# Two masked cross-attention layers with normalisation and a feed-forward block

A Trainium2 kernel in raw Bass, and a series of changes to it. Each change is traced through the code, then its result is given.

A preparation loop over four batches normalises the context, projects keys and values, and stores them as two images per batch in DRAM through `img0` and `img1`. The main loop then runs 16 tiles of 512 rows in a software pipeline: stage A of one tile (first attention layer, residual and norm) beside stage B of the tile before (second attention layer and feed-forward). Matrix products with weights use fp16 high and low parts, with PSUM banks shared as rings. The sync engine issues all printed DMAs. Each engine has its own instruction stream, and counters such as `pe_a`, `act_a` and `dve_a`, with targets computed by `Steps.upto`, order the engines against each other.

## The inputs

The reference program's inputs, by name, type and shape:

~~~text
x: float32 [4, 2048, 512]
ctx_1024: float32 [4, 154, 512]
mask_BxS2_bf1: bool [4, 154]
L0_xattn_Wq: float32 [512, 512]
L0_xattn_Wk: float32 [512, 512]
L0_xattn_Wv: float32 [512, 512]
L0_xattn_Wo: float32 [512, 512]
L0_xattn_g_q: float32 [512]
L0_xattn_g_c: float32 [512]
L0_xattn_g_out: float32 [512]
L1_xattn_W_q: float32 [512, 128]
L1_xattn_W_k: float32 [512, 128]
L1_xattn_W_v: float32 [512, 128]
L1_xattn_W_o: float32 [128, 512]
L1_xattn_w1: float32 [512, 512]
L1_xattn_b1: float32 [512]
L1_xattn_w2: float32 [512, 512]
L1_xattn_b2: float32 [512]
~~~

## The kernel

This version passes the check below. Parts that the changes do not touch are left out, as marked.

~~~python
from contextlib import ExitStack
import concourse.bass as bass
from concourse import mybir
F32 = mybir.dt.float32
F16 = mybir.dt.float16
U8 = mybir.dt.uint8
ALU = mybir.AluOpType
ACT = mybir.ActivationFunctionType
AX = mybir.AxisListType
P = 128
D = 512
C = D // P
B, S, SK = 4, 2048, 154
KM = 128
KR = SK - KM
KP = 32
KA = KM + KP
T = 512
SUB = T // P
NT = B * S // T
TPB = S // T
H0, D0 = 16, 32
# ... lines 23 to 25 left out
EPS = 1e-6
WS = 64.0
UNIT = 2 * SK
# ... lines 29 to 33 left out
    def __init__(self, names):
        self.names = names.split() if isinstance(names, str) else list(names)
        assert len(set(self.names)) == len(self.names)
        self.at = {n: i + 1 for i, n in enumerate(self.names)}
    def upto(self, turn, name):
        return turn * len(self.names) + self.at[name]
def nums(fmt, n):
    return [fmt.format(i) for i in range(n)]
def order_sc0():
    return [("s", 0), ("s", 1), ("v", 0), ("s", 2), ("v", 1), ("s", 3), ("v", 2), ("v", 3)]
PRE_ACT = Steps("sq sqr")
PRE_POOL = Steps("r")
PRE_PE = Steps("ta0 tb0 k0 k1 k2 k3 v0 vr0 ta1 tb1 kk v1 vr1")
PRE_DVE = Steps("masks ms sc0 cn0 ct0 sum0 mean0 ck0 cks0 k0_0 k0_1 k0_2 k0_3 kst0 v0 vr0 "
                "ct1 sum1 mean1 ck1 cks1 kk km kst1 v1 vr1")
PE_A = Steps(nums("xt{}", SUB) + nums("q{}", G0) + nums("m{}", 32) + ["mt"]
             + [n for k, g in order_sc0() for n in (nums(f"s{g}" + "{}", 4) + [f"r{g}"] if k == "s" else [f"v{g}"])]
             + ["dt"] + nums("rb{}", G0) + nums("y{}", SUB) + nums("x2t{}", SUB))
ACT_A = Steps(nums("sq{}", SUB) + nums("xh{}", SUB) + nums("qh{}", G0) + ["negm"]
# ... lines 53 to 55 left out
DVE_A = Steps(["ms"] + nums("xn{}", SUB) + nums("xl{}", SUB) + nums("ql{}", G0) + nums("mx{}", 32) + nums("o{}", G0)
              + ["dm", "dd", "dg", "rc"] + [n for m in range(G0) for n in (f"on{m}", f"ol{m}")]
              + nums("y{}", SUB) + ["msy"] + nums("x2_{}", SUB) + nums("x2l{}", SUB))
POOL_A = Steps(["r"] + nums("rr{}", G0) + ["ry"])
PE_B = Steps(["q"] + nums("m{}", 16) + ["mt"]
             + [n for g in range(G1) for n in nums(f"s{g}" + "{}", 4) + [f"r{g}", f"v{g}"]]
             + ["od0", "od1", "ot"] + nums("xo{}", C) + nums("h{}", C) + nums("f{}", C) + nums("t{}", SUB))
ACT_B = Steps(["qh", "negm"] + [n for g in range(G1) for n in nums(f"e{g}" + "{}", 4) + [f"er{g}", f"od{g}"]]
              + ["oh"] + nums("xh{}", C) + nums("h{}", C) + nums("t{}", SUB))
DVE_B = Steps(["ql"] + nums("mx{}", 16) + ["rc0", "on0", "rc1", "on1", "ol"]
              + ["xo0", "xo1", "xl0", "xo2", "xl1", "xo3", "xl2", "xl3"]
              + [n for f in range(C) for n in (f"hh{f}", f"hl{f}")] + nums("f{}", C))
POOL_B = Steps(nums("xb{}", C))
RING_A = nums("xt{}", SUB) + nums("q{}", G0) + nums("m{}", 32) + ["mt"] \
    + [n for k, g in order_sc0() if k == "s" for n in nums(f"s{g}" + "{}", 4) + [f"r{g}"]] \
    + ["dt"] + nums("rb{}", G0) + nums("y{}", SUB) + nums("x2t{}", SUB)
READER_A = {**{f"xt{s}": ("dve", f"xl{s}") for s in range(SUB)}, **{f"q{m}": ("dve", f"ql{m}") for m in range(G0)},
# ... lines 73 to 77 left out
RING_B = ["q"] + nums("m{}", 16) + ["mt"] + [n for g in range(G1) for n in nums(f"s{g}" + "{}", 4) + [f"r{g}"]] \
    + ["od0", "od1", "ot"] + nums("xo{}", C) + nums("h{}", C) + nums("f{}", C) + nums("t{}", SUB)
READER_B = {"q": ("dve", "ql"), **{f"m{n}": ("dve", f"mx{n}") for n in range(16)}, "mt": ("act", "negm"),
# ... lines 81 to 85 left out
NB_A, NB_B = 3, 2
QS0 = D0 ** -0.5 / WS
QS1 = D1 ** -0.5 / WS
def bank_before(ring, nbanks, unit):
    i = ring.index(unit)
    same = [j for j in range(len(ring)) if j % nbanks == i % nbanks]
    k = same.index(i)
    return (ring[same[k - 1]], 0) if k else (ring[same[-1]], 1)
def bank_a(unit):
    return RING_A.index(unit) % NB_A
def bank_b(unit):
    return RING_B.index(unit) % NB_B
def static_first(t):
    return isinstance(t, int) and t == 0
def batch_of(t):
    return t // TPB
def build(nc, x, ctxt, mask, mask_col, wq, wk, wv, wo, gq, gc, gout, wq1, wk1, wv1, wo1, w1t, b1, w2t, b2, out):
    stack = ExitStack()
    with stack:
        def sb(name, shape, dt=F32):
            return stack.enter_context(nc.sbuf_tensor(name, shape, dt))
        def sem(name):
            return stack.enter_context(nc.semaphore(name))
# ... lines 109 to 133 left out
        AT = sb("AT", [P, 2, C, T], F16)
# ... lines 135 to 146 left out
        XT = sb("XT", [P, C, T])
        XS = sb("XS", [P, 2, C, T], F16)
# ... lines 149 to 151 left out
        OD = sb("OD", [P, G1, T])
# ... lines 153 to 158 left out
        HS = sb("HS", [P, 2, C, T], F16)
# ... lines 160 to 171 left out
        WKV = Qst[:, :, :].rearrange("p (w q c) n -> p w q c n", w=2, q=2)
# ... lines 173 to 182 left out
        psum = [stack.enter_context(nc.psum_tensor(f"bank{i}", [P, T], F32)) for i in range(8)]
        ring_a, bank_o, bank_d, ring_b, bank_o1 = psum[0:3], psum[3], psum[4], psum[5:7], psum[7]
        image0 = nc.dram_tensor("image0", [B * P, IMG0 // 2], F32, kind="Internal").ap()
        image1 = nc.dram_tensor("image1", [B * P, IMG1 // 2], F32, kind="Internal").ap()
# ... lines 187 to 193 left out
        N_ZERO = 9 + 6 + 1 + 4 * G1 + 2
# ... lines 195 to 199 left out
        N_STACK = 12 * 16
        block = stack.enter_context(nc.Block())
        BIG = [(wk, gc_c, lambda q, c: WKV[:, 0, q, c, :]), (wv, gc_c, lambda q, c: WKV[:, 1, q, c, :]),
               (wq, gq_c, lambda q, c: WQ[:, q, c, :]), (wo, None, lambda q, c: WO[:, q, c, :]),
               (w1t, None, lambda q, c: W1[:, q, c, :]), (w2t, None, lambda q, c: W2[:, q, c, :])]
        SMALL = [(wk1, lambda q: WKV1[:, 0, q, :, :].rearrange("p c n -> p (c n)")),
                 (wv1, lambda q: WKV1[:, 1, q, :, :].rearrange("p c n -> p (c n)")),
                 (wq1, lambda q: WQ1[:, q, :, :].rearrange("p c n -> p (c n)")),
                 (wo1, lambda q: WO1[:, q, 0, :])]
        def started(e):
            e.wait_ge(image_out, 32 * B)
            e.wait_ge(weight_split, 4 * len(BIG) + len(SMALL))
        @block.sync
        def _(sp):
            for v, dst in ((gq, gq_c), (gc, gc_c), (b1, b1_c), (b2, b2_c)):
                sp.dma_start(dst[:, :], v).then_inc(vec_in, 16)
            sp.dma_start(gout_b[:, :], gout.rearrange("(a n) -> a n", a=1).to_broadcast([P, D])).then_inc(vec_in, 16)
            for i, (w, _) in enumerate(SMALL):
                src = w.rearrange("(c p) n -> p c n", p=P)
                dst = stage_small[:, i, :].rearrange("p (c n) -> p c n", c=src.shape[1])
                sp.dma_start(dst, src).then_inc(weights_in, 16)
            for i, (w, _, _) in enumerate(BIG):
                if i >= 2:
                    sp.wait_ge(weight_split, 4 * (i - 1) + len(SMALL))
                    sp.wait_ge(stage_in[i % 2], 16 * (i // 2))
                sp.dma_start(stage[i % 2][:, :, :], w.rearrange("(c p) n -> p c n", p=P)).then_inc(stage_in[i % 2], 16)
            sp.wait_ge(pre_zero, N_ZERO)
            def value(v):
                return v if isinstance(v, int) else sp.to_reg(v)
            with sp.Fori(0, B) as b:
                arrived = value(128 * b)
                sp.wait_ge(pre_dve, b * len(PRE_DVE.names))
                sp.wait_ge(ctx_in, arrived)
                sp.dma_start(crow[:, 0, :], ctxt[bass.ds(b * SK, KM), :]).then_inc(ctx_in, 16)
                sp.dma_start(crow[0:KR, 1, :], ctxt[bass.ds(b * SK + KM, KR), :]).then_inc(ctx_in, 16)
                sp.dma_start(mrow_u8[:, :], mask[bass.ds(b, 1), :].to_broadcast([P, SK])).then_inc(ctx_in, 16)
                sp.dma_start(mcol_u8[:, :], mask_col[bass.ds(b * SK, KM), :]).then_inc(ctx_in, 16)
                for j in range(4):
                    sp.dma_start(mrem_u8[32 * j:32 * j + KR, :],
                                 mask_col[bass.ds(b * SK + KM, KR), :]).then_inc(ctx_in, 16)
                sp.wait_ge(pre_dve, PRE_DVE.upto(b, "vr0"))
                sp.dma_start(image0[bass.ds(b * P, P), :], img0[:, :].bitcast(F32)).then_inc(image_out, 16)
                sp.wait_ge(pre_dve, PRE_DVE.upto(b, "vr1"))
                sp.dma_start(image1[bass.ds(b * P, P), :], img1[:, :].bitcast(F32)).then_inc(image_out, 16)
            started(sp)
            def step(a, b_, x_next):
                one_a, stack_a = (value(16 * a), value(N_STACK * a)) if a is not None else (None, None)
                one_b, stack_b = (value(16 * b_), value(N_STACK * b_)) if b_ is not None else (None, None)
                if b_ is not None:
                    if not static_first(b_):
                        sp.wait_ge(pe_b, PE_B.upto(b_ - 1, "v1"))
                        sp.wait_ge(kv1_in, one_b)
                    sp.dma_start(img1[:, :].bitcast(F32), image1[bass.ds(batch_of(b_) * P, P), :]).then_inc(kv1_in, 16)
                if a is not None:
                    if not static_first(a):
                        sp.wait_ge(pe_a, PE_A.upto(a - 1, "v3"))
                        sp.wait_ge(kv0_in, one_a)
                    sp.dma_start(img0[:, :].bitcast(F32), image0[bass.ds(batch_of(a) * P, P), :]).then_inc(kv0_in, 16)
                if b_ is not None:
                    if not static_first(b_):
                        sp.wait_ge(pe_b, PE_B.upto(b_ - 1, "r1"))
                        sp.wait_ge(stack1_in, stack_b)
                    sp.wait_ge(dve_b, DVE_B.upto(b_, "ql"))
                    sp.wait_ge(act_b, ACT_B.upto(b_, "qh"))
                    for piece, part in enumerate((0, 0, 1)):
                        for j in range(4):
                            sp.dma_start(Q1st[32 * piece:32 * piece + 32, j, :],
                                         Q1s[32 * j:32 * j + 32, part, :]).then_inc(stack1_in, 16)
                if a is not None:
                    if not static_first(a):
                        sp.wait_ge(pe_a, PE_A.upto(a - 1, "r3"))
                        sp.wait_ge(stack0_in, stack_a)
                    sp.wait_ge(act_a, ACT_A.upto(a, "qh3"))
                    sp.wait_ge(dve_a, DVE_A.upto(a, "ql3"))
                    for piece, part in enumerate((0, 0, 1)):
                        for j in range(4):
                            sp.dma_start(Qst[32 * piece:32 * piece + 32, j::4, :],
                                         Qs[32 * j:32 * j + 32, part, :, :]).then_inc(stack0_in, 16)
                if b_ is not None:
                    sp.wait_ge(act_b, ACT_B.upto(b_, "negm"))
                    if not static_first(b_):
                        sp.wait_ge(max1_in, one_b)
                    sp.dma_start(Q1st[96:98, :, :], negm1[:, :]).then_inc(max1_in, 16)
                if a is not None:
                    sp.wait_ge(act_a, ACT_A.upto(a, "negm"))
                    if not static_first(a):
                        sp.wait_ge(max0_in, one_a)
                    sp.dma_start(Qst[96:97, :, :], negm[:, :]).then_inc(max0_in, 16)
                if b_ is not None:
                    for s in range(SUB):
                        sp.wait_ge(act_b, ACT_B.upto(b_, f"t{s}"))
                        sp.dma_start(out[bass.ds(b_ * T + s * P, P), :], outb[:, s % 2, :]).then_inc(out_done[s % 2], 16)
                if x_next is not None:
                    arrived, read = value(16 * x_next), value(DVE_A.upto(a, "y3"))
                    sp.wait_ge(x_in, arrived)
                    sp.wait_ge(dve_a, read)
                    load_x(x_next)
            def load_x(t):
                sp.dma_start(xin[:, :, :], x[bass.ds(t * T, T), :].rearrange("(s p) d -> p s d", p=P)).then_inc(x_in, 16)
            load_x(0)
            step(0, None, 1)
            step(1, 0, 2)
            with sp.Fori(1, NT - 2) as i:
                step(i + 1, i, i + 2)
            step(NT - 1, NT - 2, None)
            step(None, NT - 1, None)
            for k in range(2):
                sp.wait_ge(out_done[k], 2 * 16 * NT)
        @block.gpsimd
        def _(pool):
            pool.memset(ident[:, :], 0.0).then_inc(const_ready, 1)
            pool.memset(quad[:, :], 0.0).then_inc(const_ready, 1)
            pool.memset(par[:, :], 0.0).then_inc(const_ready, 1)
            pool.memset(sel[:, :], 0.0).then_inc(const_ready, 1)
            pool.memset(mhalf[:, :], -0.5).then_inc(const_ready, 1)
            pool.memset(one[:, :], 1.0).then_inc(const_ready, 1)
            pool.memset(K1st, 0.0).then_inc(const_ready, 1)
            pool.wait_ge(const_ready, 7)
            pool.affine_select(out=ident[:, :], in_=ident[:, :], compare_op=ALU.not_equal, fill=1.0, base=0,
                               pattern=[[-1, P]], channel_multiplier=1).then_inc(const_ready, 1)
            pool.affine_select(out=sel[:, :], in_=sel[:, :], compare_op=ALU.is_gt, fill=1.0, base=0,
                               pattern=[[D1, H1]], channel_multiplier=-1).then_inc(const_ready, 1)
            pool.affine_select(out=quad[:, :], in_=quad[:, :], compare_op=ALU.is_gt, fill=1.0, base=0,
                               pattern=[[32, 4]], channel_multiplier=-1).then_inc(const_ready, 1)
            pool.wait_ge(const_ready, 10)
            pool.affine_select(out=sel[:, :], in_=sel[:, :], compare_op=ALU.is_gt, fill=0.0, base=D1,
                               pattern=[[D1, H1]], channel_multiplier=-1).then_inc(const_ready, 1)
            pool.affine_select(out=quad[:, :], in_=quad[:, :], compare_op=ALU.is_gt, fill=0.0, base=32,
                               pattern=[[32, 4]], channel_multiplier=-1).then_inc(const_ready, 1)
            pool.wait_ge(const_ready, 12)
            with pool.Fori(0, B) as b:
                pool.wait_ge(pre_dve, PRE_DVE.upto(b, "ms"))
                pool.tensor_tensor(rsc[:, :], msc[:, :], mhalf[:, 0:2], ALU.pow).then_inc(pre_pool, 1)
            started(pool)
            def norm_x(a):
                pool.wait_ge(dve_a, DVE_A.upto(a, "ms"))
                pool.tensor_tensor(r1[:, :], ms[:, :], mhalf[:, :], ALU.pow).then_inc(pool_a, 1)
            def spread(a, m):
                if m == 0:
                    pool.wait_ge(dve_a, DVE_A.upto(a, "rc"))
                if m >= 2:
                    pool.wait_ge(pe_a, PE_A.upto(a, f"rb{m - 2}"))
# ... lines 342 to 345 left out
            def norm_y(a):
                pool.wait_ge(dve_a, DVE_A.upto(a, "msy"))
                pool.tensor_tensor(ry[:, :], msy[:, :], mhalf[:, :], ALU.pow).then_inc(pool_a, 1)
            def add_b2(b_, m):
                pool.wait_ge(dve_b, DVE_B.upto(b_, f"xl{m}"))
                pool.tensor_tensor(XT[:, m, :], XT[:, m, :], b2_c[:, m:m + 1].to_broadcast([P, T]), ALU.add).then_inc(pool_b, 1)
            def step(a, b_):
                if a is not None:
                    norm_x(a)
                if b_ is not None:
                    for m in range(C):
                        add_b2(b_, m)
                if a is not None:
                    for m in range(G0):
                        spread(a, m)
                    norm_y(a)
# ... lines 362 to 367 left out
        def _(act):
            act.wait_ge(weights_in, 16 * len(SMALL))
            for i, (_, dst) in enumerate(SMALL):
                act.activation(dst(0), stage_small[:, i, :], ACT.Copy, scale=WS).then_inc(weight_hi, 1)
# ... lines 372 to 380 left out
            with act.Fori(0, B) as b:
                act.wait_ge(ctx_in, 128 * b + 128)
                act.activation(junk[:, :], crow[:, 0, :], ACT.Square, accum_out=ssc[:, 0:1]).then_inc(pre_act, 1)
                act.activation(junk2[0:KP, :], crow[0:KP, 1, :], ACT.Square, accum_out=ssc[0:KP, 1:2]).then_inc(pre_act, 1)
            started(act)
            def norm_x(a):
                act.wait_ge(x_in, 16 * a + 16)
                for s in range(SUB):
                    if s >= 2:
# ... lines 390 to 392 left out
            def x_hi(a, s):
                act.wait_ge(pe_a, PE_A.upto(a, f"xt{s}"))
                act.activation(AT[:, 0, :, s * P:(s + 1) * P], ring_a[bank_a(f"xt{s}")][:, :].rearrange(
                    "p (c q) -> p c q", c=C), ACT.Copy).then_inc(act_a, 1)
            def q_hi(a, m):
                act.wait_ge(pe_a, PE_A.upto(a, f"q{m}"))
                if m == 0 and not static_first(a):
                    act.wait_ge(stack0_in, N_STACK * a)
                act.activation(Qs[:, 0, m, :], ring_a[bank_a(f"q{m}")][:, :], ACT.Copy,
                               scale=QS0).then_inc(act_a, 1)
            def neg_max(a):
                act.wait_ge(pe_a, PE_A.upto(a, "mt"))
                if not static_first(a):
                    act.wait_ge(max0_in, 16 * a)
                act.activation(negm[:, :], ring_a[bank_a("mt")][0:H0, :], ACT.Copy, scale=-1.0).then_inc(act_a, 1)
            def exps(a, g):
                for j in range(5):
                    unit = f"s{g}{j}" if j < 4 else f"r{g}"
                    act.wait_ge(pe_a, PE_A.upto(a, unit))
                    act.activation(Pr[:, 5 * (g % 2) + j, :], ring_a[bank_a(unit)][:, :], ACT.Exp).then_inc(act_a, 1)
            def den(a):
                act.wait_ge(pe_a, PE_A.upto(a, "v3"))
                act.activation(Dsb[:, :], bank_d[:, :], ACT.Copy).then_inc(act_a, 1)
            def o_hi(a, m):
                act.wait_ge(dve_a, DVE_A.upto(a, f"on{m}"))
                act.activation(AT[:, 0, m, :], Ou[:, m, :], ACT.Copy).then_inc(act_a, 1)
            def y_sq(a, s):
                act.wait_ge(dve_a, DVE_A.upto(a, f"y{s}"))
                if s >= 2:
                    act.wait_ge(act_a, ACT_A.upto(a, f"sqy{s - 2}"))
                act.activation(junk[:, :] if s % 2 else junk2[:, :], ybuf[:, s, :], ACT.Square,
                               accum_out=ssy[:, s:s + 1]).then_inc(act_a, 1)
            def x2_evac(a, s):
                act.wait_ge(pe_a, PE_A.upto(a, f"x2t{s}"))
                src = ring_a[bank_a(f"x2t{s}")][:, :].rearrange("p (c q) -> p c q", c=C)
                act.activation(XT[:, :, s * P:(s + 1) * P], src, ACT.Copy).then_inc(act_a, 1)
                act.activation(XS[:, 0, :, s * P:(s + 1) * P], src, ACT.Copy).then_inc(act_a, 1)
            def q1_hi(b_):
                act.wait_ge(pe_b, PE_B.upto(b_, "q"))
                if not static_first(b_):
                    act.wait_ge(stack1_in, N_STACK * b_)
                act.activation(Q1s[:, 0, :], ring_b[bank_b("q")][:, :], ACT.Copy, scale=QS1).then_inc(act_b, 1)
            def neg_max1(b_):
                act.wait_ge(pe_b, PE_B.upto(b_, "mt"))
                if not static_first(b_):
                    act.wait_ge(max1_in, 16 * b_)
                act.activation(negm1[:, :], ring_b[bank_b("mt")][0:H1, :], ACT.Copy, scale=-1.0).then_inc(act_b, 1)
            def exps1(b_, g):
                for j in range(5):
                    unit = f"s{g}{j}" if j < 4 else f"r{g}"
                    act.wait_ge(pe_b, PE_B.upto(b_, unit))
                    act.activation(P1[:, j, :], ring_b[bank_b(unit)][:, :], ACT.Exp).then_inc(act_b, 1)
            def od(b_, g):
                act.wait_ge(pe_b, PE_B.upto(b_, f"v{g}"))
                act.activation(OD[:, g, :], bank_o1[:, :], ACT.Copy).then_inc(act_b, 1)
            def o1_hi(b_):
                act.wait_ge(pe_b, PE_B.upto(b_, "ot"))
                act.activation(O1s[:, 0, :], ring_b[bank_b("ot")][:, :], ACT.Copy).then_inc(act_b, 1)
            def x_split(b_, m):
                act.wait_ge(dve_b, DVE_B.upto(b_, f"xo{m}"))
                act.activation(XS[:, 0, m, :], XT[:, m, :], ACT.Copy).then_inc(act_b, 1)
            def hidden(b_, f):
                act.wait_ge(pe_b, PE_B.upto(b_, f"h{f}"))
                if f >= 2:
                    act.wait_ge(dve_b, DVE_B.upto(b_, f"hl{f - 2}"))
                act.activation(Ht[:, f % 2, :], ring_b[bank_b(f"h{f}")][:, :], ACT.Relu, bias=b1_c[:, f:f + 1],
                               scale=1.0 / WS).then_inc(act_b, 1)
            def out_copy(b_, s):
                act.wait_ge(pe_b, PE_B.upto(b_, f"t{s}"))
                if s >= 2 or not static_first(b_):
                    act.wait_ge(out_done[s % 2], 16 * (2 * b_ + s // 2))
                act.activation(outb[:, s % 2, :], ring_b[bank_b(f"t{s}")][:, :], ACT.Copy).then_inc(act_b, 1)
            def step(a, b_):
                A, Bq = a is not None, b_ is not None
                if A: norm_x(a)
                if Bq: q1_hi(b_)
                if A:
                    for s in range(SUB):
                        x_hi(a, s)
                    for m in range(G0):
                        q_hi(a, m)
                if Bq:
                    neg_max1(b_)
                    exps1(b_, 0)
                    od(b_, 0)
                    exps1(b_, 1)
                    od(b_, 1)
                    o1_hi(b_)
                    for m in range(C):
                        x_split(b_, m)
                    hidden(b_, 0)
                    hidden(b_, 1)
                if A: neg_max(a)
                if Bq:
                    hidden(b_, 2)
                    hidden(b_, 3)
                if A:
                    for g in range(G0):
                        exps(a, g)
                    den(a)
                    for m in range(G0):
                        o_hi(a, m)
                if Bq:
                    for s in range(SUB):
                        out_copy(b_, s)
                if A:
                    for s in range(SUB):
                        y_sq(a, s)
                    for s in range(SUB):
                        x2_evac(a, s)
            step(0, None)
            step(1, 0)
            with act.Fori(1, NT - 1) as i:
                step(i + 1, i)
            step(None, NT - 1)
        @block.vector
        def _(dve):
            zeroed = [(img0[:, :].bitcast(F32), 0.0), (img1[:, K1_ST:].bitcast(F32), 0.0), (crow[:, 1, :], 0.0),
                      (cn[:, 1, :], 0.0), (mrem_u8[:, :], 0), (inv[0], 1.0), (inv[1], 0.0), (ssc[:, :], 1.0),
                      (valid[:, :], 0.0)]
            for ap, v in zeroed:
                dve.memset(ap, v).then_inc(pre_zero, 1)
            dve.wait_ge(pre_zero, len(zeroed))
            later = [(Kst[96:97, :, :], 1.0), (inv[1][:, SK:KA], 1.0)] \
                + [(valid[32 * j:32 * j + KR, :], 1.0) for j in range(4)]
            for ap, v in later:
                dve.memset(ap, v).then_inc(pre_zero, 1)
            dve.wait_ge(pre_zero, len(zeroed) + len(later))
            dve.memset(V1[:, :, D1:2 * D1], 1.0).then_inc(pre_zero, 1)
            for g in range(G1):
                for j in range(4):
                    dve.tensor_copy(V1r[32 * j:32 * j + 32, g, 32 * j + D1:32 * j + 2 * D1],
                                    valid[32 * j:32 * j + 32, :].to_broadcast([32, D1])).then_inc(pre_zero, 1)
            dve.wait_ge(const_ready, 12)
            dve.tensor_copy(K1st[96:98, :, :].rearrange("p (j a) k -> p j a k", a=2),
                            ident[96:98, 96:98].unsqueeze(1).unsqueeze(3).to_broadcast([2, 4, 2, KA])).then_inc(pre_zero, 1)
            dve.tensor_reduce(par[:, :], sel[:, :].rearrange("p (j a) -> p a j", a=2), AX.X, ALU.add).then_inc(pre_zero, 1)
            for i, (_, dst) in enumerate(SMALL):
                dve.wait_ge(weight_hi, i + 1)
                dve.scalar_tensor_tensor(dst(1), stage_small[:, i, :], WS, dst(0), ALU.mult, ALU.subtract).then_inc(weight_split, 1)
            dve.wait_ge(vec_in, 16 * 5)
            done_g = 0
            for i, (_, g, dst) in enumerate(BIG):
                if g is not None:
                    dve.wait_ge(stage_in[i % 2], 16 * (i // 2 + 1))
                    for c in range(C):
                        dve.tensor_scalar(stage[i % 2][:, c, :], stage[i % 2][:, c, :], g[:, c:c + 1], None,
                                          ALU.mult).then_inc(weight_g, 1)
                for c in range(C):
                    dve.wait_ge(weight_hi, len(SMALL) + 4 * i + c + 1)
                    dve.scalar_tensor_tensor(dst(1, c), stage[i % 2][:, c, :], WS, dst(0, c), ALU.mult,
                                             ALU.subtract).then_inc(weight_split, 1)
            with dve.Fori(0, B) as b:
                def done(name):
                    dve.wait_ge(pre_dve, PRE_DVE.upto(b, name))
                dve.wait_ge(ctx_in, 128 * b + 128)
                dve.wait_ge(image_out, 32 * b)
                dve.tensor_copy(mcol[:, :], mcol_u8[:, :])
                dve.tensor_copy(mrem[:, :], mrem_u8[:, :])
                dve.tensor_scalar(inv[0][:, 0:SK], mrow_u8[:, :], -1.0, 1.0, ALU.mult, ALU.add).then_inc(pre_dve, 1)
                dve.wait_ge(pre_act, PRE_ACT.upto(b, "sqr"))
                dve.tensor_scalar(msc[:, :], ssc[:, :], 1.0 / D, EPS, ALU.mult, ALU.add).then_inc(pre_dve, 1)
                dve.wait_ge(pre_pool, PRE_POOL.upto(b, "r"))
                dve.tensor_tensor(scl[:, 0:1], rsc[:, 0:1], mcol[:, :], ALU.mult)
                dve.tensor_tensor(scl[:, 1:2], rsc[:, 1:2], mrem[:, :], ALU.mult).then_inc(pre_dve, 1)
                done("sc0")
                dve.tensor_scalar(cn[:, 0, :], crow[:, 0, :], scl[:, 0:1], None, ALU.mult)
                dve.tensor_scalar(cn[0:KP, 1, :], crow[0:KP, 1, :], scl[0:KP, 1:2], None, ALU.mult).then_inc(pre_dve, 1)
                for layer in range(2):
                    L = str(layer)
                    dve.wait_ge(pre_pe, PRE_PE.upto(b, "tb" + L))
                    dve.tensor_copy(cT[:, :, 0:KM], psum[0][:, :].rearrange("p (c k) -> p c k", c=C))
                    dve.tensor_copy(cT[:, :, KM:KA], psum[1][:, 0:C * KP].rearrange("p (c k) -> p c k", c=C)).then_inc(pre_dve, 1)
                    done("ct" + L)
                    dve.tensor_reduce(csum[:, :], cT, AX.X, ALU.add)
                    dve.tensor_reduce(cnt[:, :], inv[layer][:, 0:SK], AX.X, ALU.add).then_inc(pre_dve, 1)
                    done("sum" + L)
                    dve.tensor_scalar(cntv[:, :], cnt[:, :], -1.0, float(SK), ALU.mult, ALU.add).then_inc(pre_tmp, 1)
                    dve.wait_ge(pre_tmp, 6 * b + 3 * layer + 1)
                    dve.tensor_scalar(cntm[:, :], cntv[:, :], 1.0, None, ALU.max).then_inc(pre_tmp, 1)
                    dve.wait_ge(pre_tmp, 6 * b + 3 * layer + 2)
                    dve.reciprocal(cntr[:, :], cntm[:, :]).then_inc(pre_tmp, 1)
                    dve.wait_ge(pre_tmp, 6 * b + 3 * layer + 3)
                    dve.tensor_scalar(mean[:, :], csum[:, :], cntr[:, :], None, ALU.mult).then_inc(pre_dve, 1)
                    done("mean" + L)
                    for c in range(C):
                        ins = dve.scalar_tensor_tensor(ck32[:, c, :], inv[layer], mean[:, c:c + 1], cT[:, c, :],
                                                       ALU.mult, ALU.add)
                    dve.tensor_copy(cvs[:, 0, :, :], cT).then_inc(pre_dve, 1)
                    done("ck" + L)
                    dve.tensor_copy(cks[:, 0, :, :], ck32)
                    dve.tensor_tensor(cvs[:, 1, :, :], cT, cvs[:, 0, :, :], ALU.subtract).then_inc(pre_tmp2, 1)
                    dve.wait_ge(pre_tmp2, 2 * b + layer + 1)
                    dve.tensor_tensor(cks[:, 1, :, :], ck32, cks[:, 0, :, :], ALU.subtract).then_inc(pre_dve, 1)
                    if layer == 0:
                        for m in range(G0):
# ... lines 589 to 591 left out
                            dve.scalar_tensor_tensor(KTs[:, 1, m, :], psum[2 + m][:, 0:KA], 1.0 / WS, KTs[:, 0, m, :],
                                                     ALU.mult, ALU.subtract).then_inc(pre_dve, 1)
                        done("k0_3")
                        for j in range(4):
# ... lines 596 to 598 left out
                            ins = dve.tensor_copy(Kblk[32 * j:32 * j + 32, :, j * SK:(j + 1) * SK],
                                                  KTs[32 * j:32 * j + 32, 0, :, 0:SK])
                        ins.then_inc(pre_dve, 1)
                        dve.wait_ge(pre_pe, PRE_PE.upto(b, "v0"))
                        dve.tensor_copy(E0[:, 0:3 * 33 + 1:33], mcol[:, :].to_broadcast([P, 4]))
                        dve.tensor_scalar(E0r[:, 4:8], quad[:, :], mrem[:, :], None, ALU.mult)
                        dve.tensor_scalar(V0, psum[6][:, :], 1.0 / WS, None, ALU.mult).then_inc(pre_dve, 1)
                        dve.wait_ge(pre_pe, PRE_PE.upto(b, "vr0"))
                        for j in range(4):
                            q = slice(32 * j, 32 * j + 32)
                            ins = dve.tensor_scalar(V0r[q, :, 32 * j:32 * j + 32], psum[7][q, 0:G0 * D0].rearrange(
                                "p (m d) -> p m d", m=G0), 1.0 / WS, None, ALU.mult)
                        ins.then_inc(pre_dve, 1)
                    else:
                        dve.wait_ge(pre_pe, PRE_PE.upto(b, "kk"))
                        dve.tensor_scalar(KTs[:, 0, 0, :], psum[2][:, 0:KA], 1.0 / WS, None, ALU.mult).then_inc(pre_kt, 1)
                        dve.wait_ge(pre_kt, 5 * b + 5)
                        dve.scalar_tensor_tensor(KTs[:, 1, 0, :], psum[2][:, 0:KA], 1.0 / WS, KTs[:, 0, 0, :],
                                                 ALU.mult, ALU.subtract).then_inc(pre_dve, 1)
                        done("kk")
                        for a in range(2):
                            ins = dve.tensor_scalar(KTs[:, :, 1 + a, :], KTs[:, :, 0, :], par[:, a:a + 1], None, ALU.mult)
                        ins.then_inc(pre_dve, 1)
                        done("km")
                        for j in range(4):
# ... lines 624 to 626 left out
                        for h in range(H1):
                            ins = dve.tensor_scalar(K1blk[:, h * SK:(h + 1) * SK], KTs[:, 0, 0, 0:SK], sel[:, h:h + 1],
                                                    None, ALU.mult)
                        ins.then_inc(pre_dve, 1)
                        dve.wait_ge(pre_pe, PRE_PE.upto(b, "v1"))
                        dve.tensor_scalar(V1[:, :, 0:D1], psum[6][:, 0:H1 * D1].rearrange("p (h d) -> p h d", h=H1),
                                          1.0 / WS, None, ALU.mult).then_inc(pre_dve, 1)
                        dve.wait_ge(pre_pe, PRE_PE.upto(b, "vr1"))
                        for j in range(4):
                            q = slice(32 * j, 32 * j + 32)
                            ins = dve.tensor_scalar(V1r[q, :, 32 * j:32 * j + D1], psum[7][q, 0:G1 * D1].rearrange(
                                "p (g d) -> p g d", g=G1), 1.0 / WS, None, ALU.mult)
                        ins.then_inc(pre_dve, 1)
            started(dve)
            def norm_x(a, s):
                if s == 0:
                    dve.wait_ge(act_a, ACT_A.upto(a, "sq3"))
                    dve.tensor_scalar(ms[:, :], ss[:, :], 1.0 / D, EPS, ALU.mult, ALU.add).then_inc(dve_a, 1)
                    dve.wait_ge(pool_a, POOL_A.upto(a, "r"))
                if s >= 2:
                    dve.wait_ge(pe_a, PE_A.upto(a, f"xt{s - 2}"))
                dve.tensor_scalar(xn[:, s % 2, :], xin[:, s, :], r1[:, s:s + 1], None, ALU.mult).then_inc(dve_a, 1)
            def x_lo(a, s):
                dve.wait_ge(act_a, ACT_A.upto(a, f"xh{s}"))
                q = slice(s * P, (s + 1) * P)
                dve.tensor_tensor(AT[:, 1, :, q], ring_a[bank_a(f"xt{s}")][:, :].rearrange("p (c q) -> p c q", c=C),
                                  AT[:, 0, :, q], ALU.subtract).then_inc(dve_a, 1)
            def q_lo(a, m):
                dve.wait_ge(act_a, ACT_A.upto(a, f"qh{m}"))
                if m == 0 and not static_first(a):
                    dve.wait_ge(stack0_in, N_STACK * a)
                dve.scalar_tensor_tensor(Qs[:, 1, m, :], ring_a[bank_a(f"q{m}")][:, :], QS0, Qs[:, 0, m, :],
                                         ALU.mult, ALU.subtract).then_inc(dve_a, 1)
            def maxima(a, n):
                s, m, half = n // 8, n % 8 // 2, n % 2
                dve.wait_ge(pe_a, PE_A.upto(a, f"m{n}"))
                dve.tensor_reduce(mx[:, s, 4 * m + 2 * half:4 * m + 2 * half + 2],
                                  ring_a[bank_a(f"m{n}")][:, 0:UNIT].rearrange("p (h k) -> p h k", h=2),
                                  AX.X, ALU.max).then_inc(dve_a, 1)
            def o_evac(a, m):
                dve.wait_ge(pe_a, PE_A.upto(a, f"v{m}"))
                dve.tensor_copy(Ou[:, m, :], bank_o[:, :]).then_inc(dve_a, 1)
            def den(a):
# ... lines 670 to 674 left out
                dve.tensor_copy(dst, main).then_inc(dve_a, 1)
                dve.wait_ge(dve_a, DVE_A.upto(a, "dm"))
                dve.tensor_tensor(rq[:, :, :].rearrange("p s (m j) -> p s m j", m=4), rest, dst, ALU.add).then_inc(dve_a, 1)
                dve.wait_ge(dve_a, DVE_A.upto(a, "dd"))
                dve.tensor_scalar(dq[:, :, :], rq[:, :, :], 1e-30, None, ALU.max).then_inc(dve_a, 1)
                dve.wait_ge(dve_a, DVE_A.upto(a, "dg"))
                dve.reciprocal(rq[:, :, :], dq[:, :, :]).then_inc(dve_a, 1)
            def o_norm(a, m):
                dve.wait_ge(pe_a, PE_A.upto(a, f"rb{m}"))
                if m == 0:
                    dve.wait_ge(dve_a, DVE_A.upto(a, "o3"))
                dve.tensor_tensor(Ou[:, m, :], ring_a[bank_a(f"rb{m}")][:, :], Ou[:, m, :], ALU.mult).then_inc(dve_a, 1)
            def o_lo(a, m):
                dve.wait_ge(act_a, ACT_A.upto(a, f"oh{m}"))
                dve.tensor_tensor(AT[:, 1, m, :], Ou[:, m, :], AT[:, 0, m, :], ALU.subtract).then_inc(dve_a, 1)
            def residual_y(a, s):
                dve.wait_ge(pe_a, PE_A.upto(a, f"y{s}"))
                dve.scalar_tensor_tensor(ybuf[:, s, :], ring_a[bank_a(f"y{s}")][:, :], 1.0 / WS, xin[:, s, :],
                                         ALU.mult, ALU.add).then_inc(dve_a, 1)
            def norm_y(a, s):
                if s == 0:
                    dve.wait_ge(act_a, ACT_A.upto(a, "sqy3"))
                    dve.tensor_scalar(msy[:, :], ssy[:, :], 1.0 / D, EPS, ALU.mult, ALU.add).then_inc(dve_a, 1)
                    dve.wait_ge(pool_a, POOL_A.upto(a, "ry"))
                dve.scalar_tensor_tensor(ybuf[:, s, :], ybuf[:, s, :], ry[:, s:s + 1], gout_b[:, :], ALU.mult,
                                         ALU.mult).then_inc(dve_a, 1)
            def x2_lo(a, s):
                dve.wait_ge(act_a, ACT_A.upto(a, f"x2h{s}"))
                q = slice(s * P, (s + 1) * P)
                dve.tensor_tensor(XS[:, 1, :, q], ring_a[bank_a(f"x2t{s}")][:, :].rearrange("p (c q) -> p c q", c=C),
                                  XS[:, 0, :, q], ALU.subtract).then_inc(dve_a, 1)
            def q1_lo(b_):
                dve.wait_ge(act_b, ACT_B.upto(b_, "qh"))
                if not static_first(b_):
                    dve.wait_ge(stack1_in, N_STACK * b_)
                dve.scalar_tensor_tensor(Q1s[:, 1, :], ring_b[bank_b("q")][:, :], QS1, Q1s[:, 0, :],
                                         ALU.mult, ALU.subtract).then_inc(dve_b, 1)
            def maxima1(b_, n):
                s, j = n // 4, n % 4
                dve.wait_ge(pe_b, PE_B.upto(b_, f"m{n}"))
                dve.tensor_reduce(mx1[:, s, j::4], ring_b[bank_b(f"m{n}")][:, 0:UNIT].rearrange("p (h k) -> p h k", h=2),
                                  AX.X, ALU.max).then_inc(dve_b, 1)
# ... lines 717 to 724 left out
            def o1_lo(b_):
                dve.wait_ge(act_b, ACT_B.upto(b_, "oh"))
                dve.tensor_tensor(O1s[:, 1, :], ring_b[bank_b("ot")][:, :], O1s[:, 0, :], ALU.subtract).then_inc(dve_b, 1)
            def residual_x(b_, m):
                dve.wait_ge(pe_b, PE_B.upto(b_, f"xo{m}"))
                dve.scalar_tensor_tensor(XT[:, m, :], ring_b[bank_b(f"xo{m}")][:, :], 1.0 / WS, XT[:, m, :],
                                         ALU.mult, ALU.add).then_inc(dve_b, 1)
            def x_split(b_, m):
                dve.wait_ge(act_b, ACT_B.upto(b_, f"xh{m}"))
                dve.tensor_tensor(XS[:, 1, m, :], XT[:, m, :], XS[:, 0, m, :], ALU.subtract).then_inc(dve_b, 1)
            def hidden(b_, f):
                dve.wait_ge(act_b, ACT_B.upto(b_, f"h{f}"))
                dve.tensor_copy(HS[:, 0, f, :], Ht[:, f % 2, :]).then_inc(dve_b, 1)
                dve.wait_ge(dve_b, DVE_B.upto(b_, f"hh{f}"))
                dve.tensor_tensor(HS[:, 1, f, :], Ht[:, f % 2, :], HS[:, 0, f, :], ALU.subtract).then_inc(dve_b, 1)
            def residual_out(b_, m):
                dve.wait_ge(pe_b, PE_B.upto(b_, f"f{m}"))
                dve.wait_ge(pool_b, POOL_B.upto(b_, f"xb{m}"))
                dve.scalar_tensor_tensor(XT[:, m, :], ring_b[bank_b(f"f{m}")][:, :], 1.0 / WS, XT[:, m, :],
                                         ALU.mult, ALU.add).then_inc(dve_b, 1)
            def step(a, b_):
                A, Bq = a is not None, b_ is not None
# ... lines 747 to 811 left out
        def _(pe):
            PASSES = ((0, 0), (1, 0), (0, 1))
            def split_matmul(dst, lhs, rhs, chunks):
# ... lines 815 to 819 left out
                return ins
            pe.wait_ge(const_ready, 8)
            pe.wait_ge(weight_split, 4 * 2 + len(SMALL))
            with pe.Fori(0, B) as b:
                for layer in range(2):
                    L = str(layer)
                    src = cn if layer == 0 else crow
                    if layer == 0:
                        pe.wait_ge(pre_dve, PRE_DVE.upto(b, "cn0"))
                    else:
                        pe.wait_ge(pre_dve, PRE_DVE.upto(b, "vr0"))
                    for c in range(C):
                        ins = pe.transpose(psum[0][:, c * P:(c + 1) * P], src[:, 0, c * P:(c + 1) * P], ident[:, :])
# ... lines 833 to 836 left out
                    ins.then_inc(pre_pe, 1)
                    pe.wait_ge(pre_dve, PRE_DVE.upto(b, "cks" + L))
                    if layer == 0:
                        for m in range(G0):
# ... lines 841 to 868 left out
            def free_a(a, unit):
                wait_bank(RING_A, NB_A, READER_A, {"act": act_a, "dve": dve_a}, {"act": ACT_A, "dve": DVE_A}, a, unit)
                return ring_a[bank_a(unit)]
            def free_b(b_, unit):
                wait_bank(RING_B, NB_B, READER_B, {"act": act_b, "dve": dve_b}, {"act": ACT_B, "dve": DVE_B}, b_, unit)
                return ring_b[bank_b(unit)]
# ... lines 875 to 955 left out
            def query1(b_):
                bank = free_b(b_, "q")
                pe.wait_ge(dve_a, DVE_A.upto(b_, "x2l3"))
                split_matmul(bank[:, :], lambda p, c: WQ1[:, p, c, :], lambda q, c: XS[:, q, c, :], C).then_inc(pe_b, 1)
# ... lines 960 to 1038 left out
                def maxima(lo, hi):
                    if A:
                        for n in range(lo, hi):
                            max_unit(a, n)
# ... lines 1043 to 1108 left out
def kernel(x, ctx_1024, mask_BxS2_bf1, L0_xattn_Wq, L0_xattn_Wk, L0_xattn_Wv, L0_xattn_Wo, L0_xattn_g_q,
# ... lines 1110 to 1114 left out
    def by_chunk(v):
        return np.asarray(v).reshape(C, P).T
# ... lines 1117 to 1126 left out
    aps = {n: nc.dram_tensor(n, a.shape, mybir.dt.from_np(a.dtype), kind="ExternalInput").ap()
           for n, a in arrays.items()}
    out = nc.dram_tensor("out", (B * S, D), F32, kind="ExternalOutput").ap()
# ... lines 1130 to 1133 left out
~~~

## The check

Each version is built for the chip and then run in the instruction-level simulator with its race detector on. The run must end, and the outputs must be finite and agree with the reference within bounds. A version can fail by a data race (a PSUM bank conflict among them), a semaphore race, a deadlock, NaN or inf, wrong values, a read of memory that it has not written, or a refusal by the build. The simulator fills memory that was never written with NaN and refuses most reads of bytes that still belong to an earlier tile.

## Change 1, to the kernel above

This one passes the check and is taken as given; a later change starts from it.

~~~diff
--- before.py
+++ after.py
@@ -224,12 +224,7 @@
                     sp.wait_ge(stage_in[i % 2], 16 * (i // 2))
                 sp.dma_start(stage[i % 2][:, :, :], w.rearrange("(c p) n -> p c n", p=P)).then_inc(stage_in[i % 2], 16)
             sp.wait_ge(pre_zero, N_ZERO)
-            def value(v):
-                return v if isinstance(v, int) else sp.to_reg(v)
-            with sp.Fori(0, B) as b:
-                arrived = value(128 * b)
-                sp.wait_ge(pre_dve, b * len(PRE_DVE.names))
-                sp.wait_ge(ctx_in, arrived)
+            def load_context(b):
                 sp.dma_start(crow[:, 0, :], ctxt[bass.ds(b * SK, KM), :]).then_inc(ctx_in, 16)
                 sp.dma_start(crow[0:KR, 1, :], ctxt[bass.ds(b * SK + KM, KR), :]).then_inc(ctx_in, 16)
                 sp.dma_start(mrow_u8[:, :], mask[bass.ds(b, 1), :].to_broadcast([P, SK])).then_inc(ctx_in, 16)
@@ -237,28 +232,30 @@
                 for j in range(4):
                     sp.dma_start(mrem_u8[32 * j:32 * j + KR, :],
                                  mask_col[bass.ds(b * SK + KM, KR), :]).then_inc(ctx_in, 16)
+            def store_images(b):
                 sp.wait_ge(pre_dve, PRE_DVE.upto(b, "vr0"))
                 sp.dma_start(image0[bass.ds(b * P, P), :], img0[:, :].bitcast(F32)).then_inc(image_out, 16)
                 sp.wait_ge(pre_dve, PRE_DVE.upto(b, "vr1"))
                 sp.dma_start(image1[bass.ds(b * P, P), :], img1[:, :].bitcast(F32)).then_inc(image_out, 16)
+            load_context(0)
+            with sp.Fori(0, B - 1) as b:
+                store_images(b)
+                sp.wait_ge(image_out, 32 * b + 32)
+                load_context(b + 1)
+            store_images(B - 1)
             started(sp)
             def step(a, b_, x_next):
-                one_a, stack_a = (value(16 * a), value(N_STACK * a)) if a is not None else (None, None)
-                one_b, stack_b = (value(16 * b_), value(N_STACK * b_)) if b_ is not None else (None, None)
                 if b_ is not None:
                     if not static_first(b_):
                         sp.wait_ge(pe_b, PE_B.upto(b_ - 1, "v1"))
-                        sp.wait_ge(kv1_in, one_b)
                     sp.dma_start(img1[:, :].bitcast(F32), image1[bass.ds(batch_of(b_) * P, P), :]).then_inc(kv1_in, 16)
                 if a is not None:
                     if not static_first(a):
                         sp.wait_ge(pe_a, PE_A.upto(a - 1, "v3"))
-                        sp.wait_ge(kv0_in, one_a)
                     sp.dma_start(img0[:, :].bitcast(F32), image0[bass.ds(batch_of(a) * P, P), :]).then_inc(kv0_in, 16)
                 if b_ is not None:
                     if not static_first(b_):
                         sp.wait_ge(pe_b, PE_B.upto(b_ - 1, "r1"))
-                        sp.wait_ge(stack1_in, stack_b)
                     sp.wait_ge(dve_b, DVE_B.upto(b_, "ql"))
                     sp.wait_ge(act_b, ACT_B.upto(b_, "qh"))
                     for piece, part in enumerate((0, 0, 1)):
@@ -268,7 +265,6 @@
                 if a is not None:
                     if not static_first(a):
                         sp.wait_ge(pe_a, PE_A.upto(a - 1, "r3"))
-                        sp.wait_ge(stack0_in, stack_a)
                     sp.wait_ge(act_a, ACT_A.upto(a, "qh3"))
                     sp.wait_ge(dve_a, DVE_A.upto(a, "ql3"))
                     for piece, part in enumerate((0, 0, 1)):
@@ -277,24 +273,23 @@
                                          Qs[32 * j:32 * j + 32, part, :, :]).then_inc(stack0_in, 16)
                 if b_ is not None:
                     sp.wait_ge(act_b, ACT_B.upto(b_, "negm"))
-                    if not static_first(b_):
-                        sp.wait_ge(max1_in, one_b)
                     sp.dma_start(Q1st[96:98, :, :], negm1[:, :]).then_inc(max1_in, 16)
                 if a is not None:
                     sp.wait_ge(act_a, ACT_A.upto(a, "negm"))
                     if not static_first(a):
-                        sp.wait_ge(max0_in, one_a)
+                        sp.wait_ge(max0_in, 16 * a)
                     sp.dma_start(Qst[96:97, :, :], negm[:, :]).then_inc(max0_in, 16)
                 if b_ is not None:
                     for s in range(SUB):
                         sp.wait_ge(act_b, ACT_B.upto(b_, f"t{s}"))
                         sp.dma_start(out[bass.ds(b_ * T + s * P, P), :], outb[:, s % 2, :]).then_inc(out_done[s % 2], 16)
                 if x_next is not None:
-                    arrived, read = value(16 * x_next), value(DVE_A.upto(a, "y3"))
-                    sp.wait_ge(x_in, arrived)
-                    sp.wait_ge(dve_a, read)
+                    if a is not None:
+                        sp.wait_ge(dve_a, DVE_A.upto(a, "y3"))
                     load_x(x_next)
             def load_x(t):
+                if not static_first(t):
+                    sp.wait_ge(x_in, 16 * t)
                 sp.dma_start(xin[:, :, :], x[bass.ds(t * T, T), :].rearrange("(s p) d -> p s d", p=P)).then_inc(x_in, 16)
             load_x(0)
             step(0, None, 1)
@@ -546,7 +541,6 @@
                 def done(name):
                     dve.wait_ge(pre_dve, PRE_DVE.upto(b, name))
                 dve.wait_ge(ctx_in, 128 * b + 128)
-                dve.wait_ge(image_out, 32 * b)
                 dve.tensor_copy(mcol[:, :], mcol_u8[:, :])
                 dve.tensor_copy(mrem[:, :], mrem_u8[:, :])
                 dve.tensor_scalar(inv[0][:, 0:SK], mrow_u8[:, :], -1.0, 1.0, ALU.mult, ALU.add).then_inc(pre_dve, 1)
~~~

## Change 2, on top of change 1

~~~diff
--- before.py
+++ after.py
@@ -276,20 +276,15 @@
                     sp.dma_start(Q1st[96:98, :, :], negm1[:, :]).then_inc(max1_in, 16)
                 if a is not None:
                     sp.wait_ge(act_a, ACT_A.upto(a, "negm"))
-                    if not static_first(a):
-                        sp.wait_ge(max0_in, 16 * a)
                     sp.dma_start(Qst[96:97, :, :], negm[:, :]).then_inc(max0_in, 16)
                 if b_ is not None:
                     for s in range(SUB):
                         sp.wait_ge(act_b, ACT_B.upto(b_, f"t{s}"))
                         sp.dma_start(out[bass.ds(b_ * T + s * P, P), :], outb[:, s % 2, :]).then_inc(out_done[s % 2], 16)
                 if x_next is not None:
-                    if a is not None:
-                        sp.wait_ge(dve_a, DVE_A.upto(a, "y3"))
+                    sp.wait_ge(dve_a, DVE_A.upto(a, "y3"))
                     load_x(x_next)
             def load_x(t):
-                if not static_first(t):
-                    sp.wait_ge(x_in, 16 * t)
                 sp.dma_start(xin[:, :, :], x[bass.ds(t * T, T), :].rearrange("(s p) d -> p s d", p=P)).then_inc(x_in, 16)
             load_x(0)
             step(0, None, 1)
~~~

The change removes the sync engine's waits on `max0_in` before the `negm` copy and on `x_in` in `load_x`, and makes the `y3` wait unconditional. Two things are to be checked: whether the wait for `negm` on `act_a` implies that the previous copy into `Qst[96:97]` has landed, and whether the wait for `y3` on `dve_a` implies that the previous load of `xin` has landed and been read.

In each turn a after 0, the scalar engine's `neg_max` runs `act.wait_ge(max0_in, 16 * a)`, then writes `negm` and increments `act_a`. The sync engine issues one copy into `Qst[96:97, :, :]` per turn, worth 16, so 16 * a is the sum of all earlier copies. The scalar queue is strict FIFO, so `act_a` at `ACT_A.upto(a, "negm")` lies behind that wait. The previous copy has landed before the next is issued.

Every call of `step` with an `x_next` also has an `a`, and `x_next` is a + 1, so the `y3` wait always has a turn to name. The scalar engine's `norm_x(a)` opens with `act.wait_ge(x_in, 16 * a + 16)`, the sum of loads 0 to a. The vector engine waits for `sq3` before it increments for `ms`, and `DVE_A` lists `ms` and `xn0` to `xn3` in front of `y0` to `y3`. `residual_y(a, 3)` reads the last slice of `xin`. The load has therefore landed and all four slices have been read when `load_x` overwrites them.

Verdict: it passes the check.

Result: the version passed the check.

## Change 3, to the kernel above

~~~diff
--- before.py
+++ after.py
@@ -282,8 +282,6 @@
                     sp.dma_start(Q1st[96:98, :, :], negm1[:, :]).then_inc(max1_in, 16)
                 if a is not None:
                     sp.wait_ge(act_a, ACT_A.upto(a, "negm"))
-                    if not static_first(a):
-                        sp.wait_ge(max0_in, one_a)
                     sp.dma_start(Qst[96:97, :, :], negm[:, :]).then_inc(max0_in, 16)
                 if b_ is not None:
                     for s in range(SUB):
~~~

The change removes the sync engine's wait on `max0_in` before it copies `negm` into `Qst[96:97, :, :]`. Two things are to be checked: whether the remaining wait for `negm` on `act_a` implies that every earlier increment of `max0_in` has arrived, and whether the tensor engine's reads of the previous turn's `Qst[96:97]` have finished before the copy starts.

The copy into `Qst[96:97, :, :]` adds 16 to `max0_in` once per turn, so 16 * a increments precede the copy of turn a. On the scalar engine `neg_max(a)` runs `act.wait_ge(max0_in, 16 * a)` for every a but the static 0, and only then the activation that writes `negm` and increments `act_a`. The sync engine waits for `ACT_A.upto(a, "negm")`, which that activation completes. All earlier increments have arrived by then, and in turn 0 there are none.

`neg_max(a)` also begins with `act.wait_ge(pe_a, PE_A.upto(a, "mt"))`. `upto` multiplies a by the length of the whole list, so this count needs every unit of turn a - 1, the score units through `r3` included. The Trainium skill's page "TensorE: Matmul & The Clock Gate" states that matmuls start and complete in program order. The previous turn's reads of `Qst[96:97]` have therefore finished before `negm` is signalled, and the copy starts only after that signal.

Verdict: it passes the check.

Result: the version passed the check.

## Change 4, to the kernel above

~~~diff
--- before.py
+++ after.py
@@ -290,9 +290,7 @@
                         sp.wait_ge(act_b, ACT_B.upto(b_, f"t{s}"))
                         sp.dma_start(out[bass.ds(b_ * T + s * P, P), :], outb[:, s % 2, :]).then_inc(out_done[s % 2], 16)
                 if x_next is not None:
-                    arrived, read = value(16 * x_next), value(DVE_A.upto(a, "y3"))
-                    sp.wait_ge(x_in, arrived)
-                    sp.wait_ge(dve_a, read)
+                    sp.wait_ge(dve_a, DVE_A.upto(a, "y3"))
                     load_x(x_next)
             def load_x(t):
                 sp.dma_start(xin[:, :, :], x[bass.ds(t * T, T), :].rearrange("(s p) d -> p s d", p=P)).then_inc(x_in, 16)
@@ -546,7 +544,6 @@
                 def done(name):
                     dve.wait_ge(pre_dve, PRE_DVE.upto(b, name))
                 dve.wait_ge(ctx_in, 128 * b + 128)
-                dve.wait_ge(image_out, 32 * b)
                 dve.tensor_copy(mcol[:, :], mcol_u8[:, :])
                 dve.tensor_copy(mrem[:, :], mrem_u8[:, :])
                 dve.tensor_scalar(inv[0][:, 0:SK], mrow_u8[:, :], -1.0, 1.0, ALU.mult, ALU.add).then_inc(pre_dve, 1)
~~~

The change removes the sync engine's `x_in` wait before `load_x`, passes the `y3` count to its wait directly, and removes the vector engine's `image_out` wait in the preparation loop. Two things are to be checked: whether the `y3` wait implies that the previous load of `xin` has landed, and whether the stores from `img0` and `img1` finish reading before the vector engine writes the next batch there.

The scalar engine's `norm_x(a)` opens with `act.wait_ge(x_in, 16 * a + 16)`, which counts loads 0 to a, all that were issued before `load_x(a + 1)`. The vector engine waits for `sq3` on `act_a` before it increments for `ms`, and `DVE_A` lists `ms` in front of `y3`. `dve_a` at `y3` therefore implies that `x_in` stands at 16 * x_next, and `residual_y(a, 3)` has read the last slice.

The sync engine issues both stores of batch b - 1 before the context loads of batch b. The vector engine opens turn b with `ctx_in` at `128 * b + 128`, the full count of eight loads per batch. The load of `crow[:, 0, :]` has 128 rows on both sides, so it uses all 16 DMA engines. The Trainium skill's page "DMA: Bandwidth & Descriptors" states that within one queue of one engine a later descriptor's completion guarantees that an earlier one has finished reading. All 16 engines have read `img0` and `img1` before the vector engine writes there.

Verdict: it passes the check.

Result: the version passed the check.

## Change 5, on top of change 4

~~~diff
--- before.py
+++ after.py
@@ -290,6 +290,7 @@
                         sp.wait_ge(act_b, ACT_B.upto(b_, f"t{s}"))
                         sp.dma_start(out[bass.ds(b_ * T + s * P, P), :], outb[:, s % 2, :]).then_inc(out_done[s % 2], 16)
                 if x_next is not None:
+                    sp.wait_ge(x_in, value(16 * x_next))
                     sp.wait_ge(dve_a, DVE_A.upto(a, "y3"))
                     load_x(x_next)
             def load_x(t):
@@ -544,6 +545,7 @@
                 def done(name):
                     dve.wait_ge(pre_dve, PRE_DVE.upto(b, name))
                 dve.wait_ge(ctx_in, 128 * b + 128)
+                dve.wait_ge(image_out, 32 * b)
                 dve.tensor_copy(mcol[:, :], mcol_u8[:, :])
                 dve.tensor_copy(mrem[:, :], mrem_u8[:, :])
                 dve.tensor_scalar(inv[0][:, 0:SK], mrow_u8[:, :], -1.0, 1.0, ALU.mult, ALU.add).then_inc(pre_dve, 1)
~~~

The change restores the sync engine's `x_in` wait before `load_x`, with its count passed through `value`, and the vector engine's `image_out` wait in the preparation loop. Two things are to be checked: whether the count `32 * b` on `image_out` is reachable and covers every earlier store from `img0` and `img1`, and whether `16 * x_next` on `x_in` counts exactly the loads issued before.

Each batch stores `img0` and `img1` once, 16 increments each, so batches 0 to b - 1 bring `image_out` to 32 * b: 0, 32, 64 and 96 over the four turns. The stores of batch b - 1 wait for `vr0` and `vr1` of that batch on `pre_dve`. The vector engine has made both increments before it enters turn b, so its wait depends on nothing that it still owes. A store of batch b needs `vr0` of turn b, which comes later, so no newer store can stand in for an older one. The count is reachable and covers every earlier store before the first write of the turn.

`load_x(0)` is followed by one load per `step` that has an `x_next`. Before `load_x(x_next)`, loads 0 to x_next - 1 have been issued, each worth 16 on `x_in`. The wait for `16 * x_next` is 16 in the first step and 240 in front of load 15. It names exactly those loads, and `value` only places a non-integer count in a register. The `y3` wait behind it still holds the overwrite until `residual_y(a, 3)` has read `xin`.

Verdict: it passes the check.

Result: the version passed the check.

## Change 6, on top of change 2

~~~diff
--- before.py
+++ after.py
@@ -513,7 +513,7 @@
                 for j in range(4):
                     dve.tensor_copy(V1r[32 * j:32 * j + 32, g, 32 * j + D1:32 * j + 2 * D1],
                                     valid[32 * j:32 * j + 32, :].to_broadcast([32, D1])).then_inc(pre_zero, 1)
-            dve.wait_ge(const_ready, 12)
+            dve.wait_ge(const_ready, 11)
             dve.tensor_copy(K1st[96:98, :, :].rearrange("p (j a) k -> p j a k", a=2),
                             ident[96:98, 96:98].unsqueeze(1).unsqueeze(3).to_broadcast([2, 4, 2, KA])).then_inc(pre_zero, 1)
             dve.tensor_reduce(par[:, :], sel[:, :].rearrange("p (j a) -> p a j", a=2), AX.X, ALU.add).then_inc(pre_zero, 1)
@@ -536,11 +536,11 @@
                 def done(name):
                     dve.wait_ge(pre_dve, PRE_DVE.upto(b, name))
                 dve.wait_ge(ctx_in, 128 * b + 128)
+                dve.wait_ge(image_out, 32 * b)
                 dve.tensor_copy(mcol[:, :], mcol_u8[:, :])
                 dve.tensor_copy(mrem[:, :], mrem_u8[:, :])
                 dve.tensor_scalar(inv[0][:, 0:SK], mrow_u8[:, :], -1.0, 1.0, ALU.mult, ALU.add).then_inc(pre_dve, 1)
-                dve.wait_ge(pre_act, PRE_ACT.upto(b, "sqr"))
-                dve.tensor_scalar(msc[:, :], ssc[:, :], 1.0 / D, EPS, ALU.mult, ALU.add).then_inc(pre_dve, 1)
+                done("masks")
                 dve.wait_ge(pre_pool, PRE_POOL.upto(b, "r"))
                 dve.tensor_tensor(scl[:, 0:1], rsc[:, 0:1], mcol[:, :], ALU.mult)
                 dve.tensor_tensor(scl[:, 1:2], rsc[:, 1:2], mrem[:, :], ALU.mult).then_inc(pre_dve, 1)
~~~

The change lowers the vector engine's `const_ready` wait to 11, adds an `image_out` wait, and replaces the `pre_act` wait and the `msc` computation with `done("masks")`. Two things are to be checked: whether eleven increments of `const_ready` guarantee the final `ident` and `sel` that the next instructions read, and whether `msc` is written and `pre_dve` still reaches each count awaited, including `ms` on the GpSimd engine.

GpSimd makes ten increments of `const_ready`, waits for 10, then issues the second selects on `sel` and on `quad`. Each of its cores takes instructions in strict FIFO order, and an instruction completes when all eight cores have finished it, so the eleventh increment belongs to `sel`. `ident` was final at the eighth. Eleven suffices for the two instructions that read them.

In turn 0 the vector engine passes `image_out` at 0, and the `inv[0]` write brings `pre_dve` to 1. `done("masks")` asks for 1 and passes. The next line waits for `pre_pool` at `PRE_POOL.upto(b, "r")`, which is 1. GpSimd makes that increment only after `PRE_DVE.upto(b, "ms")`, which is 2. The second `pre_dve` increment was on the removed `msc` line; the next one is on `scl[:, 1:2]`, behind the `pre_pool` wait. `pre_dve` stays at 1 and `pre_pool` at 0, each waiting for the other.

`msc` also has no writer left, a second fault, but GpSimd's read of it stands behind the wait for 2.

Verdict: it deadlocks.

Result: the version deadlocked.

~~~text
DeadlockException: Deadlock detected!
simulate(): machine quiescent with 28 timeline(s) still parked — deadlock:
  core 0 I-1408: parked on SemWait { wait: SyncWait { sync_type: semaphore, id: 110, ant_name: Some("pre_pool"), wait_mode: sem_ge_reg, wait_value: None, wait_reg: Some("DVE_tmp_1405") }, receive_overhead_ns: 7 }
  core 0 I-1409: parked on DeviceAcquire { device: Engine { engine: DVE, component: WAIT_STAGE }, role: OTHER, parts: DeviceParts { mask: 65535, mode: 0 } }
  core 0 I-1411: parked on DeviceAcquire { device: Engine { engine: DVE, component: WAIT_STAGE }, role: OTHER, parts: DeviceParts { mask: 65535, mode: 0 } }
  core 0 I-2604: parked on DeviceAcquire { device: Engine { engine: PE, component: WAIT_STAGE }, role: OTHER, parts: DeviceParts { mask: 65535, mode: 0 } }
[cut]
~~~
